# A change to a kernel

A Trainium2 kernel in raw Bass. Each change is traced through the code before it is run; then its result is given, and at the end why.

## The inputs

From the reference program:

~~~python
kernel_name = 'mk_adaln_ffn_d2_seqx_r8_d4e09d'
~~~

The reference program's inputs, by name, type and shape:

~~~text
x: float32 [4, 256, 256]
cond_2048: float32 [4, 256]
L0_cond_W_ih: float32 [256, 768]
L0_cond_W_hh: float32 [256, 768]
L0_cond_b_ih: float32 [768]
L0_cond_b_hh: float32 [768]
L0_ffn_router_w: float32 [256, 8]
L0_ffn_gate_up_w: float32 [8, 256, 256]
L0_ffn_down_w: float32 [8, 128, 256]
L0_ffn_shared_gate_w: float32 [256, 128]
L0_ffn_shared_up_w: float32 [256, 128]
L0_ffn_shared_down_w: float32 [128, 256]
L1_cond_b: float32 [256]
L1_ffn_router_w: float32 [8, 256]
L1_ffn_down_w: float32 [8, 16, 256]
L1_ffn_up_w: float32 [8, 256, 16]
~~~

## The kernel

This version passes the check below.

~~~python
from contextlib import ExitStack
import concourse.bass as bass
from concourse import mybir
F32 = mybir.dt.float32
ALU = mybir.AluOpType
ACT = mybir.ActivationFunctionType
AX = mybir.AxisListType
P = 128
B = 4
D = 256
T = 256
HALVES = D // P
STEPS = P // B
CHUNKS = T // STEPS
G3 = 3 * D
HB = HALVES * B
QUADS = 4
QF = P // QUADS
BLOCK = HALVES * QF
E0, I0 = 8, 128
E1, I1 = 8, 16
UNITS = E0 + 1
TAPS = 4
CARRY = (TAPS - 1) * B
def build(nc, x_c, small_d, bias_d, w_ih_d, w_hh_d, r0_d, gu_d, dn_d, sg_d, su_d, sd_d, r1_d, d1_d, u1_d, out_c):
    with ExitStack() as ctx:
        def sb(name, shape, dt=F32):
            return ctx.enter_context(nc.sbuf_tensor(name, shape, dt))
        def bank(name, shape):
            return ctx.enter_context(nc.psum_tensor(name, shape, F32))
        def sem(name):
            return ctx.enter_context(nc.semaphore(name))
        w_ih = sb("w_ih", [P, HALVES, G3])
        w_hh = sb("w_hh", [P, HALVES, G3])
        gate_up = sb("gate_up", [P, UNITS, HALVES, 2 * I0])
        down = sb("down", [P, UNITS, D])
        router0 = sb("router0", [P, HALVES, E0])
        proj1 = sb("proj1", [P, HALVES, E1 * I1 + E1])
        up1 = sb("up1", [P, D])
        ident = sb("ident", [P, P])
        ones = sb("ones", [P, HALVES, P])
        z_bias_rows = sb("z_bias_rows", [1, 2, D])
        z_bias = sb("z_bias", [1, D])
        r_bias = sb("r_bias", [P, HALVES])
        small = sb("small", [P, HALVES, B + 5])
        cond = small[:, :, 0:B]
        b_in, b_hn, conv_b, b_ir, b_hr = (small[:, :, B + i] for i in range(5))
        table_warm = sb("table_warm", [P, 1])
        before = sb("before", [P, E0, E0])
        hid = [sb(f"hid{i}", [P, 3 * HB + 2]) for i in range(2)]
        turned_r = sb("turned_r", [P, BLOCK])
        r_arg = sb("r_arg", [P, HALVES, B])
        z_rows = sb("z_rows", [P, BLOCK])
        cand_mul = sb("cand_mul", [P, 4 * HB])
        cand_in = sb("cand_in", [P, (STEPS - 1) * 4 * HB + 4 * BLOCK])
        cand_out = sb("cand_out", [P, 4 * HB])
        upd_mul = sb("upd_mul", [P, 3 * BLOCK])
        gi_z = sb("gi_z", [P, D])
        gi_r = sb("gi_r", [P, HALVES, STEPS, B])
        hist = sb("hist", [P, HALVES, P])
        moe0_x = sb("moe0_x", [P, HALVES, P])
        x_pre = sb("x_pre", [P, HALVES, P])
        x_res = sb("x_res", [P, HALVES, P])
        x1 = sb("x1", [P, HALVES, CARRY + P])
        logits0 = sb("logits0", [P, E0])
        sig0 = sb("sig0", [P, E0])
        pairs = sb("pairs", [P, E0, 2, E0])
        rank = sb("rank", [P, E0])
        probs = sb("probs", [P, E0])
        sig_gate = sb("sig_gate", [P, I0])
        act_gate = sb("act_gate", [P, I0])
        hidden0 = [sb(f"hidden0_{i}", [P, I0]) for i in range(2)]
        hidden0_c = [sb(f"hidden0_c_{i}", [P, P]) for i in range(2)]
        y = sb("y", [P, HALVES, P])
        hx1 = sb("hx1", [P, E1 * I1 + E1])
        top1 = sb("top1", [P, 1])
        neg_top1 = sb("neg_top1", [P, 1])
        sig_up = sb("sig_up", [P, E1])
        sig_dn = sb("sig_dn", [P, E1])
        expd = sb("expd", [P, E1])
        total = sb("total", [P, 1])
        chosen = sb("chosen", [P, E1])
        gate1 = sb("gate1", [P, E1])
        sig_hx = sb("sig_hx", [P, E1 * I1])
        act1 = sb("act1", [P, E1 * I1])
        gated1 = sb("gated1", [P, E1 * I1])
        gated1_c = sb("gated1_c", [P, P])
        out_sb = sb("out_sb", [P, HALVES, P])
        ps_r = bank("ps_r", [P, 512])
        ps_hn = bank("ps_hn", [P, 512])
        ps_z = bank("ps_z", [P, 512])
        ps_gi = bank("ps_gi", [P, 512])
        ps_gu = bank("ps_gu", [P, 512])
        ps_t = bank("ps_t", [P, 512])
        ps_moe0 = bank("ps_moe0", [P, 512])
        ps_moe1 = bank("ps_moe1", [P, 512])
        loaded_gru = sem("loaded_gru")
        loaded_in = sem("loaded_in")
        loaded_small = sem("loaded_small")
        loaded_moe = sem("loaded_moe")
        pool_const = sem("pool_const")
        cleared = sem("cleared")
        biases_ready = sem("biases_ready")
        masks_ready = sem("masks_ready")
        x_pre_loaded = sem("x_pre_loaded")
        x_res_loaded = sem("x_res_loaded")
        stored = sem("stored")
        h_ready = sem("h_ready")
        r_summed = sem("r_summed")
        hn_summed = sem("hn_summed")
        z_summed = sem("z_summed")
        r_turned = sem("r_turned")
        r_arg_ready = sem("r_arg_ready")
        z_rows_ready = sem("z_rows_ready")
        cand_parts = sem("cand_parts")
        arg_ready = sem("arg_ready")
        upd_parts = sem("upd_parts")
        hist_kept = sem("hist_kept")
        gi_used = sem("gi_used")
        gi_summed = sem("gi_summed")
        gi_z_ready = sem("gi_z_ready")
        gi_r_ready = sem("gi_r_ready")
        in_summed = sem("in_summed")
        in_ready = sem("in_ready")
        moe0_x_ready = sem("moe0_x_ready")
        logits0_summed = sem("logits0_summed")
        logits0_ready = sem("logits0_ready")
        sig0_ready = sem("sig0_ready")
        rank0_step = sem("rank0_step")
        gu_summed = sem("gu_summed")
        sig_gate_ready = sem("sig_gate_ready")
        act_gate_ready = sem("act_gate_ready")
        hidden0_ready = sem("hidden0_ready")
        hidden0_turned = sem("hidden0_turned")
        hidden0_c_ready = sem("hidden0_c_ready")
        down_summed = sem("down_summed")
        x1_ready = sem("x1_ready")
        conv_step = sem("conv_step")
        proj1_summed = sem("proj1_summed")
        hx1_ready = sem("hx1_ready")
        top1_ready = sem("top1_ready")
        exp_ready = sem("exp_ready")
        rank1_step = sem("rank1_step")
        soft_step = sem("soft_step")
        sig_hx_ready = sem("sig_hx_ready")
        act1_ready = sem("act1_ready")
        gated1_ready = sem("gated1_ready")
        gated1_turned = sem("gated1_turned")
        gated1_c_ready = sem("gated1_c_ready")
        moe1_summed = sem("moe1_summed")
        out_ready = sem("out_ready")
        carried = sem("carried")
        WARM_UPS = 5
        SMALL_LOADS, MOE_LOADS = 2, 9
        CLEARS, BIASES, POOL_CONSTS = 10, 2 + HALVES, 5
        CONV_OPS = HALVES * TAPS
        TAIL_BANKS = 4
        RANK_OPS = 4
        RANK1_OPS = 3
        SOFT_OPS = 6
        def gate_cols(w, k, gate, quad):
            cols = w[:, k, gate * D:(gate + 1) * D] if k is not None else w[:, gate * D:(gate + 1) * D]
            return cols.rearrange("p (c q f) -> p c q f", c=HALVES, q=QUADS)[:, :, quad, :]
        def gate_out(ps, quad):
            return ps[QF * quad:QF * quad + B, 0:BLOCK].rearrange("p (c f) -> p c f", c=HALVES)
        def slot(buf, slots, i):
            return buf.rearrange("p (b c n) -> p c b n", c=HALVES, n=slots)[:, :, :, i]
        def hid_cols(i, k=None):
            h = slot(hid[i % 2][:, 2:2 + 3 * HB], 3, 0)
            return h if k is None else h[:, k, :]
        def turned_slot(buf, slots, i):
            return buf.rearrange("p (f c n) -> p c f n", c=HALVES, n=slots)[:, :, :, i]
        def halves_of(block):
            return block.rearrange("p (c f) -> p c f", c=HALVES)
        def step_slots(i, half):
            steps = cand_in[:, 0:STEPS * 4 * HB].rearrange("p (s b c n) -> p s b c n", s=STEPS, b=B, c=HALVES)
            return steps[:, :, :, half, i]
        def runs_after(n, least):
            return not isinstance(n, int) or n >= least
        FIRST_LOOP, LAST_LOOP = 2, CHUNKS - 2
        def iterations(eng, run):
            run(0, gru=True, pre=True, moe0=False, moe1=False)
            run(1, gru=True, pre=True, moe0=True, moe1=False)
            with eng.Fori(FIRST_LOOP, LAST_LOOP + 1) as c:
                run(c, gru=True, pre=True, moe0=True, moe1=True)
            run(CHUNKS - 1, gru=True, pre=False, moe0=True, moe1=True)
            run(CHUNKS, gru=False, pre=False, moe0=True, moe1=True)
            run(CHUNKS + 1, gru=False, pre=False, moe0=False, moe1=True)
        def turn_at(gru):
            return 3 if gru else 8
        def down_at(gru):
            return 5 if gru else 11
        TAIL_STEPS = 3 * (UNITS - 1) + down_at(False) + 1
        def gu_bank(u, gru):
            return ps_gu if gru else (ps_gu, ps_z, ps_r, ps_hn)[u % TAIL_BANKS]
        def moe1_step(s, moe0, gru):
            return s - 6 if moe0 and not gru else s
        def turned_bank(u, gru):
            return ps_t if gru or u % 2 == 0 else ps_gi
        def rank0_at(gru):
            return 2 if gru else 1
        def unit_of(s, at):
            u, rest = divmod(s - at, 3)
            return u if rest == 0 and 0 <= u < UNITS else None
        block = ctx.enter_context(nc.Block())
        @block.sync
        def _(sp):
            sp.dma_start(small[:, :, :], small_d).then_inc(loaded_small, 16)
            sp.dma_start(z_bias_rows[:, :, :], bias_d).then_inc(loaded_small, 16)
            sp.dma_start(x_pre[:, :, :], x_c[0].rearrange("p (c t) -> p c t", c=HALVES)).then_inc(x_pre_loaded, 16)
            sp.dma_start(w_ih[:, :, :], w_ih_d).then_inc(loaded_in, 16)
            sp.dma_start(w_hh[:, :, :], w_hh_d).then_inc(loaded_gru, 16)
            def run(c, gru, pre, moe0, moe1):
                if pre:
                    sp.wait_ge(in_summed, c + 1)
                    sp.dma_start(x_pre[:, :, :], x_c[c + 1].rearrange("p (c t) -> p c t", c=HALVES))\
                      .then_inc(x_pre_loaded, 16)
                if isinstance(c, int) and c == 0:
                    sp.dma_start(gate_up[:, 1:UNITS, :, :], gu_d).then_inc(loaded_moe, 16)
                    sp.dma_start(down[:, 1:UNITS, :], dn_d).then_inc(loaded_moe, 16)
                    sp.dma_start(router0[:, :, :], r0_d).then_inc(loaded_moe, 16)
                    sp.dma_start(gate_up[:, 0, :, 0:I0], sg_d).then_inc(loaded_moe, 16)
                    sp.dma_start(gate_up[:, 0, :, I0:2 * I0], su_d).then_inc(loaded_moe, 16)
                    sp.dma_start(down[:, 0, :], sd_d).then_inc(loaded_moe, 16)
                    sp.dma_start(proj1[:, :, 0:E1 * I1], d1_d).then_inc(loaded_moe, 16)
                    sp.dma_start(proj1[:, :, E1 * I1:E1 * I1 + E1], r1_d).then_inc(loaded_moe, 16)
                    sp.dma_start(up1[:, :], u1_d).then_inc(loaded_moe, 16)
                if moe0:
                    if runs_after(c, 2):
                        sp.wait_ge(x1_ready, c - 1)
                    sp.dma_start(x_res[:, :, :], x_c[c - 1].rearrange("p (c t) -> p c t", c=HALVES))\
                      .then_inc(x_res_loaded, 16)
                if moe1:
                    sp.wait_ge(out_ready, c - 1)
                    sp.dma_start(out_c[c - 2].rearrange("p (c t) -> p c t", c=HALVES), out_sb[:, :, :])\
                      .then_inc(stored, 16)
            iterations(sp, run)
            sp.wait_ge(stored, 16 * CHUNKS)
        @block.gpsimd
        def _(pool):
            nc.gpsimd.memset(ident[:, :], 0.0).then_inc(pool_const, 1)
            nc.gpsimd.memset(before[:, :, :], 1.0).then_inc(pool_const, 1)
            nc.gpsimd.memset(ones[:, :, :], 1.0).then_inc(pool_const, 1)
            pool.wait_ge(pool_const, 3)
            nc.gpsimd.affine_select(out=ident[:, :], in_=ident[:, :], compare_op=ALU.not_equal, fill=1.0, base=0,
                                    pattern=[[-1, P]], channel_multiplier=1).then_inc(pool_const, 1)
            nc.gpsimd.affine_select(out=before[:, :, :], in_=before[:, :, :], compare_op=ALU.is_gt, fill=0.0, base=0,
                                    pattern=[[1, E0], [-1, E0]], channel_multiplier=0).then_inc(pool_const, 1)
            def run(c, gru, pre, moe0, moe1):
                if not gru:
                    return
                for s in range(STEPS):
                    pool.wait_ge(h_ready, STEPS * c + s + 2)
                    nc.gpsimd.tensor_tensor(hist[:, :, B * s:B * s + B], hid_cols(s + 1), ones[:, :, 0:B], ALU.mult)\
                      .then_inc(hist_kept, 1)
                if isinstance(c, int) and c == CHUNKS - 1:
                    return
                if runs_after(c, 1):
                    pool.wait_ge(gu_summed, UNITS * c)
                pool.wait_ge(hist_kept, STEPS * (c + 1))
                nc.gpsimd.tensor_tensor(moe0_x[:, :, :], hist[:, :, :], ones[:, :, :], ALU.mult)\
                  .then_inc(moe0_x_ready, 1)
                pool.wait_ge(moe0_x_ready, c + 1)
            iterations(pool, run)
        @block.scalar
        def _(act):
            def copy_gi_z(q):
                act.wait_ge(gi_summed, q + 1)
                if runs_after(q, 1):
                    act.wait_ge(gi_used, q)
                nc.scalar.activation(gi_z[:, :], ps_gi[:, 0:D], ACT.Copy).then_inc(gi_z_ready, 1)
            def place_gi_r(q):
                for half in range(HALVES):
                    nc.scalar.activation(
                        gi_r[:, half, :, :],
                        ps_gi[:, D + half * P:D + (half + 1) * P].rearrange("p (s b) -> p s b", b=B),
                        ACT.Identity, bias=r_bias[:, half:half + 1]).then_inc(gi_r_ready, 1)
            def place_in(q):
                act.wait_ge(in_summed, q + 1)
                for half in range(HALVES):
                    nc.scalar.activation(step_slots(2, half),
                                         ps_moe1[:, half * P:(half + 1) * P].rearrange("p (s b) -> p s b", b=B),
                                         ACT.Identity, bias=b_in[:, half:half + 1]).then_inc(in_ready, 1)
            act.wait_ge(biases_ready, BIASES)
            nc.scalar.activation(table_warm[:, :], b_in[:, 0:1], ACT.Sigmoid)
            copy_gi_z(0)
            place_gi_r(0)
            place_in(0)
            def gru_step(c, s):
                n = STEPS * c + s
                act.wait_ge(r_arg_ready, n + 1)
                nc.scalar.activation(slot(cand_mul[:, :], 4, 2), r_arg[:, :, :], ACT.Sigmoid).then_inc(cand_parts, 1)
                act.wait_ge(z_summed, n + 1)
                nc.scalar.activation(z_rows[:, :], ps_z[:, 0:BLOCK], ACT.Sigmoid).then_inc(z_rows_ready, 1)
                act.wait_ge(arg_ready, n + 1)
                four_in = cand_out[:, :].rearrange("p (j four) -> p j four", four=4)[:, :, 2:4]
                trip_out = hid[s % 2][:, 2:2 + 3 * HB].rearrange("p (j three) -> p j three", three=3)[:, :, 1:3]
                nc.scalar.activation(trip_out, four_in, ACT.Tanh, scale=-1.0).then_inc(upd_parts, 1)
            def run(c, gru, pre, moe0, moe1):
                for s in range(STEPS if gru else TAIL_STEPS):
                    if gru:
                        gru_step(c, s)
                    if moe0:
                        q = c - 1
                        if s == rank0_at(gru):
                            act.wait_ge(logits0_ready, q + 1)
                            nc.scalar.activation(sig0[:, :], logits0[:, :], ACT.Sigmoid).then_inc(sig0_ready, 1)
                        u = unit_of(s, 1)
                        if u is not None:
                            n = UNITS * q + u
                            act.wait_ge(gu_summed, n + 1)
                            if u == 0:
                                if runs_after(q, 1):
                                    act.wait_ge(hidden0_ready, n)
                                nc.scalar.activation(sig_gate[:, :], gu_bank(u, gru)[:, 0:I0], ACT.Sigmoid)\
                                  .then_inc(sig_gate_ready, 1)
                            else:
                                act.wait_ge(hidden0_ready, n)
                                if u == 1:
                                    act.wait_ge(rank0_step, RANK_OPS * (q + 1))
                                nc.scalar.activation(sig_gate[:, :], gu_bank(u, gru)[:, 0:I0], ACT.Sigmoid,
                                                     scale=probs[:, u - 1:u]).then_inc(sig_gate_ready, 1)
                        u = unit_of(s, turn_at(gru))
                        if u is not None:
                            n = UNITS * q + u
                            act.wait_ge(hidden0_turned, n + 1)
                            free = n if gru or u == 0 else n - 1
                            if runs_after(free, 1):
                                act.wait_ge(down_summed, free)
                            nc.scalar.activation(hidden0_c[u % 2][:, :], turned_bank(u, gru)[:, 0:P], ACT.Copy)\
                              .then_inc(hidden0_c_ready, 1)
                    if moe1:
                        q = c - 2
                        step = moe1_step(s, moe0, gru)
                        if step == 13:
                            act.wait_ge(top1_ready, 2 * (q + 1))
                            nc.scalar.activation(sig_up[:, :], hx1[:, E1 * I1:E1 * I1 + E1], ACT.Sigmoid,
                                                 bias=neg_top1[:, 0:1]).then_inc(exp_ready, 1)
                            nc.scalar.activation(sig_dn[:, :], hx1[:, E1 * I1:E1 * I1 + E1], ACT.Sigmoid,
                                                 bias=top1[:, 0:1], scale=-1.0).then_inc(exp_ready, 1)
                            nc.scalar.activation(sig_hx[:, :], hx1[:, 0:E1 * I1], ACT.Sigmoid).then_inc(sig_hx_ready, 1)
                        if step == 19:
                            act.wait_ge(gated1_turned, q + 1)
                            nc.scalar.activation(gated1_c[:, :], ps_moe1[:, D:D + P], ACT.Copy).then_inc(gated1_c_ready, 1)
                    if pre:
                        if s == STEPS - 2:
                            copy_gi_z(c + 1)
                        if s == STEPS - 1:
                            place_gi_r(c + 1)
                            place_in(c + 1)
            iterations(act, run)
        @block.vector
        def _(dve):
            for part in (ps_r[:, 0:BLOCK], ps_hn[:, 0:BLOCK], ps_z[:, 0:BLOCK], cand_mul[:, :], upd_mul[:, 0:3 * HB], hid[0][:, :], hid[1][:, :], x1[:, :, 0:CARRY]):
                nc.vector.memset(part, 0.0).then_inc(cleared, 1)
            for half in range(HALVES):
                nc.vector.memset(step_slots(3, half), 0.0).then_inc(cleared, 1)
            dve.wait_ge(loaded_small, 16 * SMALL_LOADS)
            nc.vector.tensor_tensor(z_bias[:, :], z_bias_rows[:, 0, :], z_bias_rows[:, 1, :], ALU.add)\
              .then_inc(biases_ready, 1)
            nc.vector.tensor_tensor(r_bias[:, :], b_ir, b_hr, ALU.add).then_inc(biases_ready, 1)
            dve.wait_ge(cleared, CLEARS)
            nc.vector.memset(slot(cand_mul[:, :], 4, 1), 1.0).then_inc(masks_ready, 1)
            nc.vector.memset(slot(cand_mul[:, :], 4, 3), -1.0).then_inc(masks_ready, 1)
            nc.vector.memset(slot(upd_mul[:, 0:3 * HB], 3, 1), 1.0).then_inc(masks_ready, 1)
            nc.vector.tensor_copy(hid_cols(0), cond).then_inc(h_ready, 1)
            for half in range(HALVES):
                nc.vector.tensor_copy(step_slots(0, half), b_hn[:, half:half + 1, None].to_broadcast([P, STEPS, B]))\
                  .then_inc(biases_ready, 1)
            dve.wait_ge(biases_ready, BIASES)
            dve.wait_ge(masks_ready, 3)
            dve.wait_ge(pool_const, POOL_CONSTS)
            def turn_rh(c, n, s):
                dve.wait_ge(r_summed, n + 1)
                nc.vector.transpose(turned_r[:, :], ps_r[:, 0:BLOCK]).then_inc(r_turned, 1)
                if s == 0:
                    dve.wait_ge(gi_r_ready, HALVES * (c + 1))
                dve.wait_ge(r_turned, n + 1)
                nc.vector.tensor_tensor(r_arg[:, :, :], halves_of(turned_r[:, :])[:, :, 0:B], gi_r[:, :, s, :], ALU.add)\
                  .then_inc(r_arg_ready, 1)
                dve.wait_ge(hn_summed, n + 1)
                nc.vector.transpose(turned_slot(cand_in[:, 4 * HB * s:4 * HB * s + 4 * BLOCK], 4, 1),
                                    halves_of(ps_hn[:, 0:BLOCK])).then_inc(cand_parts, 1)
            def candidate(c, n, s):
                dve.wait_ge(cand_parts, 2 * (n + 1))
                if s == 0:
                    dve.wait_ge(in_ready, HALVES * (c + 1))
                nc.vector.tensor_tensor_scan(cand_out[:, :], cand_mul[:, :], cand_in[:, 4 * HB * s:4 * HB * (s + 1)],
                                             0.0, ALU.mult, ALU.add).then_inc(arg_ready, 1)
            def turn_z(n):
                dve.wait_ge(z_rows_ready, n + 1)
                nc.vector.transpose(turned_slot(upd_mul[:, :], 3, 2), halves_of(z_rows[:, :])).then_inc(upd_parts, 1)
            def update(n, s):
                dve.wait_ge(upd_parts, 2 * (n + 1))
                if runs_after(n, 2):
                    dve.wait_ge(hist_kept, n - 1)
                nc.vector.tensor_tensor_scan(hid[(s + 1) % 2][:, 0:3 * HB], upd_mul[:, 0:3 * HB],
                                             hid[s % 2][:, 2:2 + 3 * HB], 0.0, ALU.mult, ALU.add).then_inc(h_ready, 1)
            def compare(values, which, op):
                at_j = values[:, None, :].to_broadcast([P, E0, E0])
                at_e = values[:, :, None].to_broadcast([P, E0, E0])
                return nc.vector.tensor_tensor(pairs[:, :, which, :], at_j, at_e, op)
            def unit_hidden(q, u, gru):
                n = UNITS * q + u
                ps_unit = gu_bank(u, gru)
                dve.wait_ge(sig_gate_ready, n + 1)
                if u == 0:
                    nc.vector.tensor_tensor(act_gate[:, :], ps_unit[:, 0:I0], sig_gate[:, :], ALU.mult)\
                      .then_inc(act_gate_ready, 1)
                else:
                    nc.vector.scalar_tensor_tensor(act_gate[:, :], ps_unit[:, 0:I0], probs[:, u - 1:u], sig_gate[:, :],
                                                   ALU.mult, ALU.mult).then_inc(act_gate_ready, 1)
                dve.wait_ge(act_gate_ready, n + 1)
                turned_units = n if gru or u == 0 else n - 1
                if runs_after(turned_units, 1):
                    dve.wait_ge(hidden0_turned, turned_units)
                if u == 0:
                    nc.vector.tensor_tensor(hidden0[u % 2][:, :], ps_unit[:, I0:2 * I0], act_gate[:, :], ALU.mult)\
                      .then_inc(hidden0_ready, 1)
                else:
                    nc.vector.scalar_tensor_tensor(hidden0[u % 2][:, :], ps_unit[:, I0:2 * I0], probs[:, u - 1:u],
                                                   act_gate[:, :], ALU.mult, ALU.mult).then_inc(hidden0_ready, 1)
            def moe0_part(q, s, gru):
                if s == rank0_at(gru):
                    dve.wait_ge(logits0_summed, q + 1)
                    nc.vector.tensor_copy(logits0[:, :], ps_t[:, 0:E0]).then_inc(logits0_ready, 1)
                if s == rank0_at(gru) + 1:
                    dve.wait_ge(logits0_ready, q + 1)
                    compare(logits0, 0, ALU.is_gt)
                    compare(logits0, 1, ALU.is_equal).then_inc(rank0_step, 1)
                    dve.wait_ge(rank0_step, RANK_OPS * q + 1)
                    nc.vector.tensor_tensor(pairs[:, :, 1, :], pairs[:, :, 1, :], before[:, :, :], ALU.mult)\
                      .then_inc(rank0_step, 1)
                if s == rank0_at(gru) + 2:
                    dve.wait_ge(rank0_step, RANK_OPS * q + 2)
                    nc.vector.tensor_reduce(rank[:, :], pairs[:, :, :, :], AX.XY, ALU.add).then_inc(rank0_step, 1)
                    dve.wait_ge(rank0_step, RANK_OPS * q + 3)
                    dve.wait_ge(sig0_ready, q + 1)
                    nc.vector.scalar_tensor_tensor(probs[:, :], rank[:, :], 1.5, sig0[:, :], ALU.is_lt, ALU.mult)\
                      .then_inc(rank0_step, 1)
                u = unit_of(s, 2)
                if u is not None:
                    unit_hidden(q, u, gru)
                if s == (STEPS - 2 if gru else TAIL_STEPS - 1):
                    dve.wait_ge(down_summed, UNITS * (q + 1))
                    dve.wait_ge(x_res_loaded, 16 * (q + 1))
                    if runs_after(q, 1):
                        dve.wait_ge(carried, q)
                    nc.vector.tensor_tensor(x1[:, :, CARRY:CARRY + P],
                                            ps_moe0[:, 0:D].rearrange("p (c t) -> p c t", c=HALVES), x_res[:, :, :],
                                            ALU.add).then_inc(x1_ready, 1)
            def conv(q, tap):
                for half in range(HALVES):
                    src = x1[:, half, B * tap:B * tap + P]
                    w = cond[:, half, tap:tap + 1]
                    if tap == 0:
                        if runs_after(q, 1):
                            dve.wait_ge(proj1_summed, q)
                        nc.vector.tensor_scalar(y[:, half, :], src, w, conv_b[:, half:half + 1], ALU.mult, ALU.add)\
                          .then_inc(conv_step, 1)
                    else:
                        dve.wait_ge(conv_step, CONV_OPS * q + HALVES * (tap - 1) + half + 1)
                        nc.vector.scalar_tensor_tensor(y[:, half, :], src, w, y[:, half, :], ALU.mult, ALU.add)\
                          .then_inc(conv_step, 1)
            def moe1_part(q, s):
                if s == 0:
                    dve.wait_ge(x1_ready, q + 1)
                if s in (0, 1, 6, 7):
                    conv(q, (0, 1, 6, 7).index(s))
                logits = hx1[:, E1 * I1:E1 * I1 + E1]
                if s == 12:
                    dve.wait_ge(proj1_summed, q + 1)
                    nc.vector.tensor_copy(hx1[:, :], ps_moe1[:, 0:E1 * I1 + E1]).then_inc(hx1_ready, 1)
                    dve.wait_ge(hx1_ready, q + 1)
                    nc.vector.tensor_reduce(top1[:, :], logits, AX.X, ALU.max).then_inc(top1_ready, 1)
                    compare(logits, 0, ALU.is_gt)
                    dve.wait_ge(top1_ready, 2 * q + 1)
                    nc.vector.tensor_scalar(neg_top1[:, :], top1[:, :], -1.0, None, ALU.mult).then_inc(top1_ready, 1)
                if s == 13:
                    compare(logits, 1, ALU.is_equal).then_inc(rank1_step, 1)
                    dve.wait_ge(rank1_step, RANK1_OPS * q + 1)
                    nc.vector.tensor_tensor(pairs[:, :, 1, :], pairs[:, :, 1, :], before[:, :, :], ALU.mult)\
                      .then_inc(rank1_step, 1)
                if s == 15:
                    dve.wait_ge(exp_ready, 2 * (q + 1))
                    nc.vector.reciprocal(sig_dn[:, :], sig_dn[:, :]).then_inc(soft_step, 1)
                    dve.wait_ge(rank1_step, RANK1_OPS * q + 2)
                    nc.vector.tensor_reduce(rank[:, :], pairs[:, :, :, :], AX.XY, ALU.add).then_inc(rank1_step, 1)
                    dve.wait_ge(soft_step, SOFT_OPS * q + 1)
                    nc.vector.tensor_tensor(expd[:, :], sig_up[:, :], sig_dn[:, :], ALU.mult).then_inc(soft_step, 1)
                    dve.wait_ge(soft_step, SOFT_OPS * q + 2)
                    nc.vector.tensor_reduce(total[:, :], expd[:, :], AX.X, ALU.add).then_inc(soft_step, 1)
                if s == 16:
                    dve.wait_ge(rank1_step, RANK1_OPS * (q + 1))
                    nc.vector.scalar_tensor_tensor(chosen[:, :], rank[:, :], 1.5, expd[:, :], ALU.is_lt, ALU.mult)\
                      .then_inc(soft_step, 1)
                    dve.wait_ge(soft_step, SOFT_OPS * q + 3)
                    nc.vector.reciprocal(total[:, :], total[:, :]).then_inc(soft_step, 1)
                    dve.wait_ge(sig_hx_ready, q + 1)
                    nc.vector.tensor_tensor(act1[:, :], hx1[:, 0:E1 * I1], sig_hx[:, :], ALU.mult)\
                      .then_inc(act1_ready, 1)
                    dve.wait_ge(soft_step, SOFT_OPS * q + 5)
                    nc.vector.tensor_scalar(gate1[:, :], chosen[:, :], total[:, 0:1], None, ALU.mult)\
                      .then_inc(soft_step, 1)
                if s == 18:
                    dve.wait_ge(act1_ready, q + 1)
                    dve.wait_ge(soft_step, SOFT_OPS * (q + 1))
                    nc.vector.tensor_tensor(gated1[:, :].rearrange("p (e i) -> p e i", e=E1),
                                            act1[:, :].rearrange("p (e i) -> p e i", e=E1),
                                            gate1[:, :, None].to_broadcast([P, E1, I1]), ALU.mult)\
                      .then_inc(gated1_ready, 1)
                if s == 24:
                    dve.wait_ge(moe1_summed, q + 1)
                    if runs_after(q, 1):
                        dve.wait_ge(stored, 16 * q)
                    nc.vector.tensor_tensor(out_sb[:, :, :], ps_moe1[:, 0:D].rearrange("p (c t) -> p c t", c=HALVES),
                                            x1[:, :, CARRY:CARRY + P], ALU.add).then_inc(out_ready, 1)
                if s == 25:
                    nc.vector.tensor_copy(x1[:, :, 0:CARRY], x1[:, :, P:P + CARRY]).then_inc(carried, 1)
            def run(c, gru, pre, moe0, moe1):
                for s in range(STEPS if gru else TAIL_STEPS):
                    if gru:
                        n = STEPS * c + s
                        turn_rh(c, n, s)
                        candidate(c, n, s)
                        turn_z(n)
                        update(n, s)
                    if moe0:
                        moe0_part(c - 1, s, gru)
                    if moe1:
                        moe1_part(c - 2, moe1_step(s, moe0, gru))
            iterations(dve, run)
        @block.tensor
        def _(pe):
            def input_z(q, s):
                n = STEPS * q + s
                if s == 0:
                    pe.wait_ge(gi_z_ready, q + 1)
                if runs_after(n, 1):
                    pe.wait_ge(z_rows_ready, n)
                for quad in range(QUADS):
                    last = nc.tensor.matmul(gate_out(ps_z, quad), ident[:, B * s:B * s + B],
                                            gate_cols(gi_z, None, 0, quad), start=True, stop=False,
                                            skip_group_check=True)
                if s == STEPS - 1:
                    last.then_inc(gi_used, 1)
            def gru_step(c, s):
                n = STEPS * c + s
                pe.wait_ge(h_ready, n + 1)
                for ps, gate, summed in ((ps_r, 0, r_summed), (ps_hn, 2, hn_summed), (ps_z, 1, z_summed)):
                    for k in range(HALVES):
                        for quad in range(QUADS):
                            last = nc.tensor.matmul(gate_out(ps, quad), hid_cols(s, k), gate_cols(w_hh, k, gate, quad),
                                                    start=(gate != 1 and k == 0), stop=(k == HALVES - 1),
                                                    skip_group_check=True)
                    last.then_inc(summed, 1)
            COLS = D // P
            PRE_PARTS = COLS + HALVES * COLS + HALVES * HALVES
            def pre_rz(q, j):
                if j == 0:
                    if runs_after(q, 1):
                        pe.wait_ge(gi_z_ready, q)
                        pe.wait_ge(gi_r_ready, HALVES * q)
                if j == COLS:
                    pe.wait_ge(x_pre_loaded, 16 * (q + 1))
                k, col = j // COLS - 1, j % COLS
                if k < 0:
                    nc.tensor.matmul(ps_gi[:, P * col:P * (col + 1)], ones[0:1, 0, :], z_bias[0:1, P * col:P * (col + 1)],
                                     start=(col == 0), stop=False, skip_group_check=True)
                elif k < HALVES:
                    nc.tensor.matmul(ps_gi[:, P * col:P * (col + 1)], x_pre[:, k, :],
                                     w_ih[:, k, D + P * col:D + P * (col + 1)], start=False, stop=(k == HALVES - 1),
                                     skip_group_check=True)
                else:
                    half, k = divmod(j - COLS - HALVES * COLS, HALVES)
                    last = nc.tensor.matmul(ps_gi[:, D + half * P:D + (half + 1) * P],
                                            w_ih[:, k, half * P:(half + 1) * P], x_pre[:, k, :], start=False,
                                            stop=(k == HALVES - 1), skip_group_check=True)
                if j == PRE_PARTS - 1:
                    last.then_inc(gi_summed, 1)
            def pre_in(q, j, moe1_done):
                half, k = j // HALVES, j % HALVES
                if j == 0:
                    if runs_after(q, 1):
                        pe.wait_ge(in_ready, HALVES * q)
                    if moe1_done is not None:
                        pe.wait_ge(out_ready, moe1_done)
                last = nc.tensor.matmul(ps_moe1[:, half * P:(half + 1) * P],
                                        w_ih[:, k, 2 * D + half * P:2 * D + (half + 1) * P], x_pre[:, k, :],
                                        start=(j == 0), stop=(k == HALVES - 1), skip_group_check=True)
                if j == 2 * HALVES - 1:
                    last.then_inc(in_summed, 1)
            def moe0_logits(q, x):
                if runs_after(q, 1):
                    pe.wait_ge(hidden0_c_ready, UNITS * q)
                for k in range(HALVES):
                    last = nc.tensor.matmul(ps_t[:, 0:E0], x[:, k, :], router0[:, k, :], start=(k == 0),
                                            stop=(k == HALVES - 1))
                last.then_inc(logits0_summed, 1)
            def moe0_part(q, s, gru):
                x = moe0_x if gru else hist
                if s == 0 and gru:
                    pe.wait_ge(moe0_x_ready, q + 1)
                elif s == 0:
                    pe.wait_ge(hist_kept, T)
                    moe0_logits(q, x)
                u = unit_of(s, 0)
                if u is not None:
                    n = UNITS * q + u - (0 if gru else TAIL_BANKS - 1)
                    if runs_after(n, 1):
                        pe.wait_ge(hidden0_ready, n)
                    nc.tensor.matmul(gu_bank(u, gru)[:, 0:2 * I0], x[:, 0, :], gate_up[:, u, 0, :], start=True,
                                     stop=False)
                u = unit_of(s, 1)
                if u is not None:
                    last = nc.tensor.matmul(gu_bank(u, gru)[:, 0:2 * I0], x[:, 1, :], gate_up[:, u, 1, :],
                                            start=False, stop=True)
                    last.then_inc(gu_summed, 1)
                if s == 2 and gru:
                    moe0_logits(q, x)
                u = unit_of(s, turn_at(gru))
                if u is not None:
                    n = UNITS * q + u
                    pe.wait_ge(hidden0_ready, n + 1)
                    if u == 0:
                        pe.wait_ge(logits0_ready, q + 1)
                    else:
                        pe.wait_ge(hidden0_c_ready, n if gru else n - 1)
                    nc.tensor.transpose(turned_bank(u, gru)[:, 0:P], hidden0[u % 2][:, :], ident[:, :]).then_inc(hidden0_turned, 1)
                u = unit_of(s, down_at(gru))
                if u is not None:
                    n = UNITS * q + u
                    pe.wait_ge(hidden0_c_ready, n + 1)
                    if u == 0 and runs_after(q, 1):
                        pe.wait_ge(x1_ready, q)
                    for half in range(HALVES):
                        last = nc.tensor.matmul(ps_moe0[:, half * P:(half + 1) * P],
                                                down[:, u, half * P:(half + 1) * P], hidden0_c[u % 2][:, :],
                                                start=(u == 0 and half == 0), stop=(u == UNITS - 1),
                                                skip_group_check=True)
                    last.then_inc(down_summed, 1)
            def moe1_part(q, s):
                if s in (8, 10):
                    k = (8, 10).index(s)
                    if k == 0:
                        pe.wait_ge(conv_step, CONV_OPS * (q + 1))
                        placed = min(q + 3, CHUNKS) if isinstance(q, int) else q + 3
                        pe.wait_ge(in_ready, HALVES * placed)
                        if runs_after(q, 1):
                            pe.wait_ge(out_ready, q)
                    last = nc.tensor.matmul(ps_moe1[:, 0:E1 * I1 + E1], y[:, k, :], proj1[:, k, :], start=(k == 0),
                                            stop=(k == HALVES - 1))
                    if k == HALVES - 1:
                        last.then_inc(proj1_summed, 1)
                if s == 19:
                    pe.wait_ge(gated1_ready, q + 1)
                    pe.wait_ge(hx1_ready, q + 1)
                    nc.tensor.transpose(ps_moe1[:, D:D + P], gated1[:, :], ident[:, :]).then_inc(gated1_turned, 1)
                if s in (20, 22):
                    half = (20, 22).index(s)
                    if half == 0:
                        pe.wait_ge(gated1_c_ready, q + 1)
                    last = nc.tensor.matmul(ps_moe1[:, half * P:(half + 1) * P], up1[:, half * P:(half + 1) * P],
                                            gated1_c[:, :], start=(half == 0), stop=True, skip_group_check=True)
                    if half == HALVES - 1:
                        last.then_inc(moe1_summed, 1)
            RZ_AT = (1, 2, 4, 5, 7, 11, 13, 14, 16, 17)
            IN_AT = (27, 27, 28, 28)
            def pre_part(q, s, moe1_done):
                for j, at in enumerate(RZ_AT):
                    if at == s:
                        pre_rz(q, j)
                for j, at in enumerate(IN_AT):
                    if at == s:
                        pre_in(q, j, moe1_done)
            LONE_WARM_UPS = {7: 6, 18: 7}
            def keep_warm(blocks=2, bank=ps_gu):
                nc.tensor.matmul(bank[:, 0:P * blocks], ident[:, :], ones[:, 0:blocks, :], start=True, stop=True)
            def run(c, gru, pre, moe0, moe1):
                if isinstance(c, int) and c == 1:
                    pe.wait_ge(loaded_moe, 16 * MOE_LOADS)
                for s in range(STEPS if gru else TAIL_STEPS):
                    if gru:
                        gru_step(c, s)
                    if moe0:
                        moe0_part(c - 1, s, gru)
                    if moe1:
                        moe1_part(c - 2, moe1_step(s, moe0, gru))
                    if pre:
                        pre_part(c + 1, s, c - 1 if moe1 else None)
                    if gru and (moe0 or s not in IN_AT) and (s >= STEPS - 2 or not moe0):
                        keep_warm()
                    elif gru and not pre and (s in RZ_AT or s in IN_AT):
                        pe.wait_ge(gi_r_ready, HALVES * CHUNKS)
                        keep_warm(1, ps_gi)
                    if not moe0 and not gru and s in LONE_WARM_UPS:
                        for _ in range(LONE_WARM_UPS[s]):
                            keep_warm()
                    if gru and s < STEPS - 1:
                        input_z(c, s + 1)
                    elif pre:
                        input_z(c + 1, 0)
            pe.wait_ge(pool_const, POOL_CONSTS)
            for _ in range(WARM_UPS):
                keep_warm()
            pe.wait_ge(biases_ready, BIASES)
            pe.wait_ge(cleared, CLEARS)
            for j in range(COLS):
                pre_rz(0, j)
            pe.wait_ge(loaded_in, 16)
            for j in range(COLS, PRE_PARTS):
                pre_rz(0, j)
            for j in range(2 * HALVES):
                pre_in(0, j, None)
            input_z(0, 0)
            pe.wait_ge(loaded_gru, 16)
            iterations(pe, run)
def kernel(x, cond_2048, L0_cond_W_ih, L0_cond_W_hh, L0_cond_b_ih, L0_cond_b_hh, L0_ffn_router_w, L0_ffn_gate_up_w,
           L0_ffn_down_w, L0_ffn_shared_gate_w, L0_ffn_shared_up_w, L0_ffn_shared_down_w, L1_cond_b, L1_ffn_router_w,
           L1_ffn_down_w, L1_ffn_up_w):
    import numpy as np
    import concourse.bacc as bacc
    from concourse.bass_utils import run_bass_kernel_spmd
    def halves(w):
        w = np.asarray(w)
        return w.reshape((HALVES, P) + w.shape[1:]).swapaxes(0, 1)
    chunked = np.asarray(x).reshape(B, CHUNKS, STEPS, HALVES, P).transpose(1, 4, 3, 2, 0)
    arrays = {
        "x_c": chunked.reshape(CHUNKS, P, D),
        "small": np.concatenate([halves(np.asarray(cond_2048).T)] + [
            halves(np.asarray(v))[:, :, None]
            for v in (L0_cond_b_ih[2 * D:], L0_cond_b_hh[2 * D:], L1_cond_b, L0_cond_b_ih[:D], L0_cond_b_hh[:D])], axis=2),
        "bias": np.stack([np.asarray(L0_cond_b_ih)[D:2 * D], np.asarray(L0_cond_b_hh)[D:2 * D]])[None],
        "w_ih": halves(L0_cond_W_ih),
        "w_hh": halves(L0_cond_W_hh),
        "r0": halves(L0_ffn_router_w),
        "gu": np.asarray(L0_ffn_gate_up_w).reshape(E0, HALVES, P, 2 * I0).transpose(2, 0, 1, 3),
        "dn": np.asarray(L0_ffn_down_w).transpose(1, 0, 2),
        "sg": halves(L0_ffn_shared_gate_w),
        "su": halves(L0_ffn_shared_up_w),
        "sd": np.asarray(L0_ffn_shared_down_w),
        "r1": halves(np.asarray(L1_ffn_router_w).T),
        "d1": halves(np.asarray(L1_ffn_down_w).transpose(2, 0, 1).reshape(D, E1 * I1)),
        "u1": np.asarray(L1_ffn_up_w).transpose(0, 2, 1).reshape(E1 * I1, D),
    }
    arrays = {f"in_{name}": np.ascontiguousarray(a) for name, a in arrays.items()}
    nc = bacc.Bacc("TRN2", target_bir_lowering=False, num_devices=1)
    args = [nc.dram_tensor(name, a.shape, mybir.dt.from_np(a.dtype), kind="ExternalInput").ap()
            for name, a in arrays.items()]
    out = nc.dram_tensor("out_c", (CHUNKS, P, D), F32, kind="ExternalOutput").ap()
    build(nc, *args, out)
    got = run_bass_kernel_spmd(nc, [arrays], core_ids=[0]).results[0]["out_c"]
    return got.reshape(CHUNKS, P, HALVES, STEPS, B).transpose(4, 0, 3, 2, 1).reshape(B, T, D)
~~~

## The check

Each version is built for the chip and then run in the instruction-level simulator with its race detector on. The run must end, and the outputs must be finite and agree with the reference within bounds. A version can fail by a data race, a semaphore race, a deadlock, NaN or inf, wrong values, a read of memory that it has not written, or a refusal by the build. The simulator fills memory that was never written with NaN and refuses most reads of bytes that still belong to an earlier tile.

## Change 1, to the kernel above

~~~diff
--- before.py
+++ after.py
@@ -67,8 +67,8 @@
         pairs = sb("pairs", [P, E0, 2, E0])
         rank = sb("rank", [P, E0])
         probs = sb("probs", [P, E0])
-        sig_gate = sb("sig_gate", [P, I0])
-        act_gate = sb("act_gate", [P, I0])
+        sig_gate = [sb(f"sig_gate{i}", [P, I0]) for i in range(2)]
+        act_gate = [sb(f"act_gate{i}", [P, I0]) for i in range(2)]
         hidden0 = [sb(f"hidden0_{i}", [P, I0]) for i in range(2)]
         hidden0_c = [sb(f"hidden0_c_{i}", [P, P]) for i in range(2)]
         y = sb("y", [P, HALVES, P])
@@ -187,14 +187,14 @@
             run(CHUNKS, gru=False, pre=False, moe0=True, moe1=True)
             run(CHUNKS + 1, gru=False, pre=False, moe0=False, moe1=True)
         def turn_at(gru):
-            return 3 if gru else 8
+            return 3 if gru else 5
         def down_at(gru):
-            return 5 if gru else 11
+            return 5 if gru else 8
         TAIL_STEPS = 3 * (UNITS - 1) + down_at(False) + 1
         def gu_bank(u, gru):
             return ps_gu if gru else (ps_gu, ps_z, ps_r, ps_hn)[u % TAIL_BANKS]
         def moe1_step(s, moe0, gru):
-            return s - 6 if moe0 and not gru else s
+            return s - 3 if moe0 and not gru else s
         def turned_bank(u, gru):
             return ps_t if gru or u % 2 == 0 else ps_gi
         def rank0_at(gru):
@@ -309,16 +309,16 @@
                         if u is not None:
                             n = UNITS * q + u
                             act.wait_ge(gu_summed, n + 1)
+                            left = n if gru or u == 0 else n - 1
+                            if runs_after(left, 1):
+                                act.wait_ge(hidden0_ready, left)
                             if u == 0:
-                                if runs_after(q, 1):
-                                    act.wait_ge(hidden0_ready, n)
-                                nc.scalar.activation(sig_gate[:, :], gu_bank(u, gru)[:, 0:I0], ACT.Sigmoid)\
+                                nc.scalar.activation(sig_gate[u % 2][:, :], gu_bank(u, gru)[:, 0:I0], ACT.Sigmoid)\
                                   .then_inc(sig_gate_ready, 1)
                             else:
-                                act.wait_ge(hidden0_ready, n)
                                 if u == 1:
                                     act.wait_ge(rank0_step, RANK_OPS * (q + 1))
-                                nc.scalar.activation(sig_gate[:, :], gu_bank(u, gru)[:, 0:I0], ACT.Sigmoid,
+                                nc.scalar.activation(sig_gate[u % 2][:, :], gu_bank(u, gru)[:, 0:I0], ACT.Sigmoid,
                                                      scale=probs[:, u - 1:u]).then_inc(sig_gate_ready, 1)
                         u = unit_of(s, turn_at(gru))
                         if u is not None:
@@ -405,21 +405,21 @@
                 ps_unit = gu_bank(u, gru)
                 dve.wait_ge(sig_gate_ready, n + 1)
                 if u == 0:
-                    nc.vector.tensor_tensor(act_gate[:, :], ps_unit[:, 0:I0], sig_gate[:, :], ALU.mult)\
+                    nc.vector.tensor_tensor(act_gate[u % 2][:, :], ps_unit[:, 0:I0], sig_gate[u % 2][:, :], ALU.mult)\
                       .then_inc(act_gate_ready, 1)
                 else:
-                    nc.vector.scalar_tensor_tensor(act_gate[:, :], ps_unit[:, 0:I0], probs[:, u - 1:u], sig_gate[:, :],
+                    nc.vector.scalar_tensor_tensor(act_gate[u % 2][:, :], ps_unit[:, 0:I0], probs[:, u - 1:u], sig_gate[u % 2][:, :],
                                                    ALU.mult, ALU.mult).then_inc(act_gate_ready, 1)
                 dve.wait_ge(act_gate_ready, n + 1)
                 turned_units = n if gru or u == 0 else n - 1
                 if runs_after(turned_units, 1):
                     dve.wait_ge(hidden0_turned, turned_units)
                 if u == 0:
-                    nc.vector.tensor_tensor(hidden0[u % 2][:, :], ps_unit[:, I0:2 * I0], act_gate[:, :], ALU.mult)\
+                    nc.vector.tensor_tensor(hidden0[u % 2][:, :], ps_unit[:, I0:2 * I0], act_gate[u % 2][:, :], ALU.mult)\
                       .then_inc(hidden0_ready, 1)
                 else:
                     nc.vector.scalar_tensor_tensor(hidden0[u % 2][:, :], ps_unit[:, I0:2 * I0], probs[:, u - 1:u],
-                                                   act_gate[:, :], ALU.mult, ALU.mult).then_inc(hidden0_ready, 1)
+                                                   act_gate[u % 2][:, :], ALU.mult, ALU.mult).then_inc(hidden0_ready, 1)
             def moe0_part(q, s, gru):
                 if s == rank0_at(gru):
                     dve.wait_ge(logits0_summed, q + 1)
~~~

### Trace

1. Hunks in order.
 - `sig_gate` and `act_gate` become lists of two [128, 128] F32 buffers (512 B more per partition each).
 - `turn_at(False)` goes 8 to 5 and `down_at(False)` 11 to 8, so `TAIL_STEPS` goes 36 to 33. This shifts transposes into `ps_t`/`ps_gi`, the `hidden0_c` copies and the `ps_moe0` matmuls.
 - `moe1_step` becomes `s - 3` in `run(CHUNKS)`.
 - ACT: the `hidden0_ready` wait becomes `left` (n, or n - 1 for a tail unit above 0), and writes go to `sig_gate[u % 2]`.
 - DVE: `unit_hidden` reads `sig_gate[u % 2]`, and writes and reads `act_gate[u % 2]`.

2. Names and space. Both ACT writes and all four DVE uses carry `[u % 2]`, and `u` is a Python int from `unit_of`. The growth of 1 KiB is small. Operands stay [128, 128] SBUF starting at partition 0, beside a PSUM `ps_unit`; each Vector instruction still has one PSUM tensor input. First reads: unit 0 writes index 0, unit 1 writes index 1, each before its own `sig_gate_ready` increment. No unwritten byte is read.

3. Does the gru path keep its old waits? There `left = n`. With q = 0, u = 0, n is 0 and `runs_after(0, 1)` skips it, as `runs_after(q, 1)` did. With q = 0, u = 1 the wait is 1. In the Fori, `n` is not an int, so the wait is emitted. These are the old values. All gru units use the one bank `ps_gu`, and the full wait n keeps ACT's read away from DVE's read of the preceding unit.

4. Is `sig_gate` safe in the tail? Here CHUNKS = 256 / 32 = 8, so q = 7 and n = 63 + u.
 - u = 0: `left` = 63, all earlier units finished, including unit 8 of q = 6, which used index 0.
 - u = 1: `left` = 63. Index 1 was last read by unit 7 of q = 6.
 - u = 4: `left` = 66, so units 0 to 2 are finished. Unit 2 was index 0's last reader.
 - u = 8: `left` = 70, units 0 to 6 finished; unit 6 was the last.
 `hidden0_ready` comes after the `act_gate` multiply, since DVE waits `act_gate_ready` in between. The overwrite is ordered.

5. Is `act_gate` ordered? DVE writes index u % 2 after `dve.wait_ge(sig_gate_ready, n + 1)`. That increment follows ACT's wait for `hidden0_ready` ≥ n - 1, which proves that unit u - 2 has read the same buffer. Its own read after write is held by `dve.wait_ge(act_gate_ready, n + 1)`.

6. PSUM banks. The weaker wait lets ACT read unit u while DVE still reads unit u - 1. In the tail `gu_bank` cycles `ps_gu, ps_z, ps_r, ps_hn`, so these banks differ. The Trainium skill's page on PSUM makes even two reads by different engines in one bank and quadrant a collision. Within one unit, DVE begins only after `sig_gate_ready` n + 1.
 PE's write of unit u waits for `hidden0_ready` ≥ 63 + u - 3: for u = 4 that is 64, so unit 0 has left `ps_gu`; for u = 8 it is 68, so unit 4 has.
 For u = 0 the value is only 60. Could q = 6's units 6 to 8 still read `ps_gu`? At s = 0 PE first runs `moe0_logits`, which waits `hidden0_c_ready` ≥ 63; each copy follows a transpose, which follows that unit's `hidden0_ready`. So those units are finished. `hist_kept` ≥ 256, waited at s = 0, puts the GRU's last reads of `ps_z`, `ps_r` and `ps_hn` behind too.

7. Transposes three steps earlier. Units 0, 1, ..., 8 turn at s = 5, 8, ..., 29 and go down at s = 8, 11, ..., 32. Even units use `ps_t`, odd ones `ps_gi`.
 - Unit 0 waits `logits0_ready` ≥ 8, so `ps_t` is free of logits.
 - Unit 1 overwrites `ps_gi`; the warm-ups there were PE's own, after `gi_r_ready` had closed ACT's last reads.
 - Unit 3 waits `hidden0_c_ready` ≥ 65, so unit 1 has been copied out of `ps_gi`. Unit 8 waits 70, covering unit 6.
 ACT writes `hidden0_c[u % 2]` after `down_summed` ≥ n - 1: u = 2 waits 64, unit 0's down. DVE rewrites `hidden0[u % 2]` after `hidden0_turned` ≥ n - 1, likewise unit u - 2. Unit 8 of q = 6 used index 0; u = 0 waits for all 63.

8. Can the earlier places make a cycle among the in-order queues? Each wait is set beside its producer's step.
 - PE s = 5 wants unit 0's hidden (DVE s = 2), which wants ACT s = 1, which wants PE s = 1. The `rank0` chain for u = 1 is DVE s = 3, before ACT s = 4.
 - PE s = 8 turns unit 1 (DVE s = 5), then unit 0's down wants ACT's copy at s = 5.
 - PE s = 14 turns unit 3 (DVE s = 11) and goes down with unit 2 (ACT s = 11).
 - DVE s = 8, unit 2, wants `hidden0_turned` 64: PE s = 5. DVE s = 26, unit 8, wants unit 6's turn: PE s = 23.
 - PE s = 24, unit 8's gate, wants unit 4: DVE s = 14.
 Each points to an earlier step, or in the same step from ACT to PE. No cycle.

9. Layer-1 work in `run(8)`, q = 6, now at step + 3.
 - conv at s = 3, 4, 9, 10; proj at PE s = 11 (wants DVE s = 10) and 13.
 - DVE s = 15 copies `hx1`; ACT s = 16 wants `top1_ready` from DVE s = 15, after its own unit 5 gate fed by PE s = 16. PE up to there wants nothing later from ACT.
 - DVE s = 18 and 19 want ACT s = 16; DVE s = 21 gives `gated1`; PE s = 22 turns it; ACT s = 22 copies it; PE s = 23 and 25 sum; DVE s = 27 wants `moe1_summed`; carry at s = 28.
 Does this meet shared buffers? `pairs` and `rank` are used by moe0 at s = 2, 3 and by moe1 at s = 15 to 19: moe0's last use is `probs`, whose `rank0_step` ACT waits for before unit 1's `sig_gate_ready`, and DVE waits for that at s = 5. `ps_moe1` has no `pre_in` here, and every reuse keeps its waits: `hx1_ready`, `gated1_c_ready`, `out_ready`.

10. The end of the tail. `x1` is written at s = 32, after DVE's wait on `carried` ≥ 7. Carry of q = 6 makes it 7 at s = 28, earlier on the queue. `down_summed` ≥ 72 comes from PE s = 32, the last `range(33)` step. The layer-1 steps need up to 25; s - 3 reaches 29, so none is dropped. Negative steps at s < 3 match nothing, and the `x1_ready` wait sits at step 0.
 `run(9)` uses s directly; 33 steps cover step 25 and warm-ups at 7 and 18. Those warm-ups write `ps_gu`, whose unit 8 reads ended before PE's transpose waited on `hidden0_ready` 72.

11. Weighing. No fault is found; arithmetic order is unchanged, so values should not move. The riskiest new access is ACT's `sig_gate[u % 2]` write in the tail while DVE is still in unit u - 1; `act.wait_ge(hidden0_ready, left)` with left = n - 1 closes it, and the four-bank `gu_bank` closes its PSUM side. The forecast is that the version passes.

Verdict before the run: it passes the check (chance of passing: 94 in 100).

### Result

The version passed the check.

## Why change 1 passed

A near version failed with a data race:

~~~text
RaceCondition: Single-core race (core 0)
WRITE(act_gate) without proper synchronization with prior op READ(act_gate) which is DVE instruction #1889, but this WRITE is only synchronized with DVE instructions through #1888.
[cut]
~~~

From that version to this one:

~~~diff
--- before.py
+++ after.py
@@ -69,5 +69,5 @@
         probs = sb("probs", [P, E0])
         sig_gate = [sb(f"sig_gate{i}", [P, I0]) for i in range(2)]
-        act_gate = sb("act_gate", [P, I0])
+        act_gate = [sb(f"act_gate{i}", [P, I0]) for i in range(2)]
         hidden0 = [sb(f"hidden0_{i}", [P, I0]) for i in range(2)]
         hidden0_c = [sb(f"hidden0_c_{i}", [P, P]) for i in range(2)]
@@ -195,5 +195,5 @@
             return ps_gu if gru else (ps_gu, ps_z, ps_r, ps_hn)[u % TAIL_BANKS]
         def moe1_step(s, moe0, gru):
-            return s - 9 if moe0 and not gru else s
+            return s - 3 if moe0 and not gru else s
         def turned_bank(u, gru):
             return ps_t if gru or u % 2 == 0 else ps_gi
@@ -406,8 +406,8 @@
                 dve.wait_ge(sig_gate_ready, n + 1)
                 if u == 0:
-                    nc.vector.tensor_tensor(act_gate[:, :], ps_unit[:, 0:I0], sig_gate[u % 2][:, :], ALU.mult)\
+                    nc.vector.tensor_tensor(act_gate[u % 2][:, :], ps_unit[:, 0:I0], sig_gate[u % 2][:, :], ALU.mult)\
                       .then_inc(act_gate_ready, 1)
                 else:
-                    nc.vector.scalar_tensor_tensor(act_gate[:, :], ps_unit[:, 0:I0], probs[:, u - 1:u], sig_gate[u % 2][:, :],
+                    nc.vector.scalar_tensor_tensor(act_gate[u % 2][:, :], ps_unit[:, 0:I0], probs[:, u - 1:u], sig_gate[u % 2][:, :],
                                                    ALU.mult, ALU.mult).then_inc(act_gate_ready, 1)
                 dve.wait_ge(act_gate_ready, n + 1)
@@ -416,9 +416,9 @@
                     dve.wait_ge(hidden0_turned, turned_units)
                 if u == 0:
-                    nc.vector.tensor_tensor(hidden0[u % 2][:, :], ps_unit[:, I0:2 * I0], act_gate[:, :], ALU.mult)\
+                    nc.vector.tensor_tensor(hidden0[u % 2][:, :], ps_unit[:, I0:2 * I0], act_gate[u % 2][:, :], ALU.mult)\
                       .then_inc(hidden0_ready, 1)
                 else:
                     nc.vector.scalar_tensor_tensor(hidden0[u % 2][:, :], ps_unit[:, I0:2 * I0], probs[:, u - 1:u],
-                                                   act_gate[:, :], ALU.mult, ALU.mult).then_inc(hidden0_ready, 1)
+                                                   act_gate[u % 2][:, :], ALU.mult, ALU.mult).then_inc(hidden0_ready, 1)
             def moe0_part(q, s, gru):
                 if s == rank0_at(gru):
~~~

The change could most easily have broken at DVE's write of `act_gate` in the tail. ACT's wait was loosened to `left = n if gru or u == 0 else n - 1`, so for u above 1 `dve.wait_ge(sig_gate_ready, n + 1)` proves only that unit u - 2 finished its `hidden0` multiply. Unit u - 1's multiply, which reads `act_gate`, need not have completed.

With two buffers, `act_gate[u % 2]` was last read by unit u - 2: at u = 4, `left` is 66, so units 0 to 2 are done, and unit 2 used index 0.

The near version has the same loosened wait and one `act_gate`. It also has `return s - 9`, which touches no access to `act_gate`; in 33 steps it reaches only layer-1 step 23 and so leaves out steps 24 and 25, a second fault that the message does not report. Its message names the buffer, a DVE read #1889, and a write ordered only through #1888. Likely #1888 is unit u - 1's `act_gate` write, which `act_gate_ready` covers, and #1889 is its `hidden0` multiply; the message does not name the units. In the kernel before the change, `act.wait_ge(hidden0_ready, n)` covered that read.

The deciding rule comes from the message: a DVE write after an earlier DVE instruction's read of the same buffer counts as a race unless a wait or an explicit drain covers the read; queue order alone does not.

The trace in hindsight. The forecast was right. Step 5 decided it: `hidden0_ready` ≥ n - 1 "proves that unit u - 2 has read the same buffer", and u % 2 makes that the right unit. Steps 4, 6 and 7 recount correctly, with 63, 66 and 70 for `left`, 64 and 68 for the gate banks, and 65 and 70 for `hidden0_c_ready`. Step 11 names `sig_gate` as the riskiest access; the near run failed at `act_gate`, which step 5 had already closed. The pass settles, for the simulator, the shortened tail of 33 steps and the doubts over a cycle in steps 8 and 9; a chip was not run.

To carry over. When a change loosens a completion wait by one unit, list every buffer that wait protected through a chain, including one that a single engine both reads and rewrites. Check that each now has a second copy indexed by the unit, or another wait or an explicit drain that covers its last use.
